# A change to a kernel

A Trainium2 kernel in raw Bass. Each change is traced through the code before it is run; then its result is given, and at the end why.

## The inputs

From the reference program:

~~~python
kernel_name = 'mk_macaron_d1_jaxref_r8_602ba0'
_drawn_inputs = setup_inputs
def setup_inputs(seed: int=0):
    np.random.seed(seed)
    _w = jnp.asarray
    def _L0_attn_setup():
        import jax, jax.numpy as jnp
        import numpy as np
        N_EMBD = 128
        N_HEAD = 16
        HEAD_DIM = N_EMBD // N_HEAD
        LATENT_DIM = N_EMBD // 2
        B, T = (4, 256)
        key = jax.random.key(seed)
        ks = jax.random.split(key, 5)
        def init(k, fan_in, fan_out):
            bound = 1.0 / np.sqrt(fan_in)
            return jax.random.uniform(k, (fan_in, fan_out), jnp.float32, -bound, bound)
        return {'x': jax.random.normal(ks[0], (B, T, N_EMBD), jnp.float32), 'Wc_down': init(ks[1], N_EMBD, LATENT_DIM), 'Wq_up': init(ks[2], LATENT_DIM, N_EMBD), 'Wkv_up': init(ks[3], LATENT_DIM, 2 * HEAD_DIM), 'Wc_proj': init(ks[4], N_EMBD, N_EMBD)}
    _L0_attn_in = _L0_attn_setup()
    def _L0_ffn_setup():
        import jax, jax.numpy as jnp
        import numpy as np
        B, N, D = (4, 256, 128)
        SPARSITY = 0.01
        key = jax.random.key(seed)
        k1, k2, k3 = jax.random.split(key, 3)
        x = jax.random.normal(k1, (B, N, D), dtype=jnp.float32)
        spatial = jax.random.normal(k2, (D, D), dtype=jnp.float32) * 0.02
        freq = jnp.fft.fft(spatial, axis=-1)
        k = int(D * SPARSITY)
        mag = jnp.abs(freq)
        kth = jax.lax.top_k(mag, k)[0][:, -1:]
        w_sparse = jnp.where(mag >= kth, freq, 0.0 + 0j)
        bias = jax.random.normal(k3, (D,), dtype=jnp.float32) * 0.01
        return {'x': x, 'w_freq_real': jnp.real(w_sparse).astype(jnp.float32), 'w_freq_imag': jnp.imag(w_sparse).astype(jnp.float32), 'bias': bias}
    _L0_ffn_in = _L0_ffn_setup()
    _d = {'L0_attn_x': _L0_attn_in['x'], 'L0_attn_Wc_down': _L0_attn_in['Wc_down'], 'L0_attn_Wq_up': _L0_attn_in['Wq_up'], 'L0_attn_Wkv_up': _L0_attn_in['Wkv_up'], 'L0_attn_Wc_proj': _L0_attn_in['Wc_proj'], 'L0_ffn_w_freq_real': _L0_ffn_in['w_freq_real'], 'L0_ffn_w_freq_imag': _L0_ffn_in['w_freq_imag'], 'L0_ffn_bias': _L0_ffn_in['bias']}
    _x0 = _d['L0_attn_x']
    _d['L0_attn_x'] = jax.random.normal(jax.random.fold_in(jax.random.key(seed), 1), (4, 1024, 128), dtype=_x0.dtype)
    del _x0
    return _d
def setup_inputs(seed=0):
    import zlib
    import numpy as np
    out = dict(_drawn_inputs(seed))
    spreads = {}
    factors = {'L0_attn_Wc_down': 4.031,
     'L0_attn_Wq_up': 8.0,
     'L0_attn_Wkv_up': 3.8,
     'L0_attn_Wc_proj': 3.942,
     'L0_ffn_bias': 6.128}
    for name, (base, spread) in spreads.items():
        noise = np.random.default_rng([zlib.crc32(name.encode()), seed]).standard_normal(out[name].shape)
        drawn = base * np.exp(spread * noise) if base else spread * noise
        out[name] = jnp.asarray(drawn.astype(out[name].dtype))
    for name, factor in factors.items():
        out[name] = (out[name] * factor).astype(out[name].dtype)
    return out
~~~

## The kernel

This version passes the check below.

~~~python
from contextlib import ExitStack
import numpy as np
import concourse.bass as bass
from concourse import mybir
B, T, D = 4, 1024, 128
HEADS, HD, LATENT = 16, 8, 64
P = 128
BLK = 512
BLOCKS = B * T // BLK
TILES = BLK // P
GH = 4
GROUPS = HEADS // GH
UNITS = B * GROUPS
BODIES = UNITS // 2
PARTS = 3
ROWS = PARTS * PARTS * HD
ROWS_ALL = 96
NT = T // P
TAIL_S1 = 6
PROBS = 4
LEAD = 12
PRO_AHEAD, EPI_BEHIND = 3, 2
PAUSES = {"proj": 2, "ffn": 2, "q": 2, "kv": 1}
POST_TICKS, JOB_TICKS = 1, 2
EPS = 1e-5
RSQRT_BITS = float(0x5F3759DF)
SCALE = 1.0 / float(np.sqrt(HD))
HIDE = -1e38
C_ID, C_COS, C_SIN, C_NSIN, C_CAUSAL, C_ALL = 0, 128, 256, 384, 512, 640
def constants():
    c = np.zeros((P, C_ALL), np.float64)
    j = np.arange(P)
    turn = 2 * np.pi * (np.outer(j, j) % P) / P
    c[:, C_ID:C_ID + P] = np.eye(P)
    c[:, C_COS:C_COS + P] = np.cos(turn)
    c[:, C_SIN:C_SIN + P] = np.sin(turn)
    c[:, C_NSIN:C_NSIN + P] = -np.sin(turn)
    c[:, C_CAUSAL:C_CAUSAL + P] = np.where(j[:, None] > j[None, :], HIDE, 0.0)
    return c.astype(np.float32)
def sweep1_tiles():
    out = []
    for tb in range(NT):
        keys = P * (tb + 1)
        for lo in range(0, keys, 512):
            width = min(512, keys - lo)
            heads = min(512 // width, GH // 2 if tb == 0 else GH)
            out += [(tb, lo, width, h, heads, lo + width == keys) for h in range(0, GH, heads)]
    return out
S1 = sweep1_tiles()
N1 = len(S1)
S1_BANKS = 3
assert N1 % S1_BANKS == 0 and LEAD % S1_BANKS == 0
def s1_cost(tile):
    return 67 + tile[2] * tile[4] / 0.96
def groups_of(k):
    out = []
    for c in range(2):
        for i in range(4 * c + 4):
            first = max(0, P * i - 512 * c)
            out.append((k, c, i, 512 - first, first))
    return out
DVE_COST = {"ln1a": 2000, "ln1b": 600, "ln2b": 600, "ln3b": 600, "ffn": 3200, "proj": 3200, "ffn3": 600,
            "q": 1400, "kv": 1000, "sel": 600, "mT": 250, "max": 800}
def body_schedule(pro, epi, s1_units):
    s1 = [(u, n) for u, lo, hi in s1_units for n in range(lo, hi)]
    done = {n: u for n, (u, t) in enumerate(s1) if t == N1 - 1}
    groups = groups_of(0) + groups_of(1)
    jobs = [(5, "sel00"), (14, "sel01"), (18, "sel10")]
    dos = []
    if pro:
        dos += [(1, "ln1a"), (4, "ln1b"), (10, "ln2b")]
        jobs += [(5, "zT"), (6, "ffn"), (11, "z2T"), (12, "q"), (14, "kv"), (16, "kT")]
    if epi:
        dos += [(12, "ln3b")]
        jobs += [(7, "yT"), (8, "proj"), (13, "z3T"), (15, "ffn3")]
    jobs, dos = sorted(jobs), sorted(dos)
    def cost(name):
        return DVE_COST.get(name[:3] if name[:3] == "sel" else name[:2] if name[:2] == "mT" else name, 0)
    total = 2 * sum(s1_cost(t) for t in S1) + sum(cost(n) for _, n in jobs + dos) + 2 * (
        DVE_COST["max"] + DVE_COST["mT"])
    work = sum(g[3] for g in groups)
    out, at, n_s1, n_st, spent = [], 0, 0, 0, 0.0
    tail = TAIL_S1 if len(s1_units) > 1 else 0
    running, since, pause = None, 0, 0
    def emit(kind, name):
        nonlocal spent
        out.append((kind, name))
        if kind != "job":
            spent += cost(name)
    for s, g in enumerate(groups):
        w = g[3]
        per = 1 if w > 256 else 2
        tiles = [(s, n_st + n, n * per, per) for n in range(GH // per)]
        n_st += len(tiles)
        for n, t in enumerate(tiles):
            out.append(("st", g, t))
            since += 1
            if running and since >= POST_TICKS:
                emit("post", running)
                pause = PAUSES.get(running, 0)
                running, since = None, 0
            elif not running and since >= JOB_TICKS + pause and jobs and jobs[0][0] <= s:
                due = [j for j in jobs if j[0] <= s]
                first = next((j for j in due if j[1][:2] in ("mT", "se")), due[0])
                jobs.remove(first)
                running, since = first[1], 0
                emit("job", running)
            upto = (at + w * (n + 1) / len(tiles)) / work * total
            while n_s1 < len(s1) - tail and spent < upto:
                out.append(("s1", n_s1, s1[n_s1]))
                spent += s1_cost(S1[s1[n_s1][1]])
                if n_s1 in done:
                    out.append(("max", done[n_s1]))
                    spent += DVE_COST["max"]
                    jobs.insert(0, (s, f"mT{done[n_s1]}"))
                    since, pause = min(since, JOB_TICKS - 5), 0
                n_s1 += 1
        at += w
        if s and s % 2 == 0:
            out += [("pv", s - 2, groups[s - 2]), ("pv", s - 1, groups[s - 1])]
        while dos and dos[0][0] <= s:
            emit("do", dos.pop(0)[1])
    if running:
        emit("post", running)
    last = [("s1", n, s1[n]) for n in range(n_s1, len(s1))]
    assert not any(n in done for n in range(n_s1, len(s1))) and not jobs and not dos
    out += last[:3] + [("pv", n, groups[n]) for n in range(len(groups) - 2, len(groups))] + last[3:5]
    out += [("job", "sel11"), ("post", "sel11")] + last[5:]
    return out
def macaron_program(nc, x, w_down, w_q, w_kv, w_proj, w_real, w_imag, bias, consts, out):
    f32, bf16 = mybir.dt.float32, mybir.dt.bfloat16
    i32 = mybir.dt.int32
    ALU, ACT, AX = mybir.AluOpType, mybir.ActivationFunctionType, mybir.AxisListType
    x_blk = x.rearrange("b (h n p) c -> (b h) p n c", n=TILES, p=P)
    out_blk = out.rearrange("b (h n p) c -> (b h) p n c", n=TILES, p=P)
    def dram(name, shape, dt):
        return nc.dram_tensor(name, shape, dt, kind="Internal").ap()
    q_dram = dram("q_parts_dram", [B, GROUPS, PARTS, HD * GH, T], bf16)
    k_dram = dram("k_rows_dram", [B, PARTS, PARTS, HD, T], bf16)
    v_dram = dram("v_dram", [B, P, T // P, 32], f32)
    x1_dram = dram("x1_dram", [BLOCKS, P, TILES * D], f32)
    y_dram = dram("y_dram", [B, T, D], f32)
    y_blk = y_dram.rearrange("b (h n p) c -> (b h) p n c", n=TILES, p=P)
    ctx = ExitStack()
    with ctx:
        def sb(name, shape, dt=f32):
            return ctx.enter_context(nc.sbuf_tensor(name, shape, dt))
        def bank(name):
            return ctx.enter_context(nc.psum_tensor(name, [P, 512], f32))
        def sem(name):
            return ctx.enter_context(nc.semaphore(name))
        const = sb("const", [P, C_ALL])
        ident, cos, sin, nsin = (const[:, c:c + P] for c in (C_ID, C_COS, C_SIN, C_NSIN))
        ident16 = sb("ident16", [P, P], bf16)
        causal16 = sb("causal16", [P, P], bf16)
        wr, wi = sb("wr", [P, D]), sb("wi", [P, D])
        wd, wq, wkv = sb("wd", [P, LATENT]), sb("wq", [LATENT, D]), sb("wkv", [LATENT, 2 * HD])
        wp = sb("wp", [P, D])
        bias_half = sb("bias_half", [P, D])
        bias_in = sb("bias_in", [P, D])
        ab = sb("ab", [P, 2 * D])
        mask_in = sb("mask_in", [P, 2 * P])
        m_half = sb("m_half", [P, D])
        wdT = sb("wdT", [LATENT, P])
        w_dq, w_dkv = sb("w_dq", [P, D]), sb("w_dkv", [P, 2 * HD])
        q1 = sb("q1", [ROWS_ALL, 2, GH, T], bf16)
        q2 = sb("q2", [ROWS_ALL, 2, GH, T], bf16)
        k1 = sb("k1", [ROWS_ALL, 2, T], bf16)
        k2 = sb("k2", [ROWS_ALL, 2, T], bf16)
        v1 = sb("v1", [P, 2, T // P, 32])
        probs = sb("probs", [P, PROBS, GH, 512])
        o_sb = sb("o_sb", [P, 512])
        rec = sb("rec", [P, TILES, GH])
        y_sb = sb("y_sb", [P, 2, T // P, GH * HD])
        mx = sb("mx", [P, 2, GH, NT])
        mx_pair = sb("mx_pair", [P, 2, 2, GH, NT // 2])
        m_rest = sb("m_rest", [P, GH * NT])
        m_parts = sb("m_parts", [P, PARTS, GH * NT], bf16)
        mT = sb("mT", [PARTS * GH * NT, P], bf16)
        def twice(name, shape, dt=f32):
            return [sb(f"{name}{m}", shape, dt) for m in range(2)]
        x_sb, xb, x1, z1, z2 = (twice(n, [P, TILES, D]) for n in ("x_sb", "xb", "x1", "z1", "z2"))
        z1T, z2T = twice("z1T", [P, BLK]), twice("z2T", [P, BLK])
        q_parts, q_rest = twice("q_parts", [P, PARTS, BLK], bf16), twice("q_rest", [P, BLK])
        k_cols, k_rest = twice("k_cols", [P, TILES, PARTS, HD], bf16), twice("k_rest", [P, TILES, HD])
        k_parts = twice("k_parts", [PARTS * HD, BLK], bf16)
        v_out = twice("v_out", [P, TILES, 32])
        y_last = twice("y_last", [P, TILES, D])
        x1_in, x2, x2b, z3, out_sb = (
            twice(n, [P, TILES, D]) for n in ("x1_in", "x2", "x2b", "z3", "out_sb"))
        y_in = sb("y_in", [P, TILES, D])
        yT, z3T = twice("yT", [P, BLK]), twice("z3T", [P, BLK])
        stats, mv, rstd, var_eps, guess_bits, newton = {}, {}, {}, {}, {}, {}
        for n in (1, 2, 3):
            for m in range(2):
                stats[n, m], mv[n, m] = sb(f"stats{n}{m}", [P, TILES, 6]), sb(f"mv{n}{m}", [P, TILES, 2])
                rstd[n, m], var_eps[n, m] = sb(f"rstd{n}{m}", [P, TILES]), sb(f"var_eps{n}{m}", [P, TILES])
                guess_bits[n, m] = sb(f"guess_bits{n}{m}", [P, TILES], i32)
                newton[n, m] = sb(f"newton{n}{m}", [P, 2, TILES])
        cell = sb("cell", [P, 2])
        dve_dot, act_dot = sb("dve_dot", [1, 64]), sb("act_dot", [1, 64])
        st = [bank(f"st{n}") for n in range(3)]
        s1p = [bank(f"s1p{n}") for n in range(3)]
        o_ps = bank("o_ps")
        misc = bank("misc")
        misc_of = [misc, o_ps]
        (init_done, x1_ready, q_ready, k_ready, v_ready, pro_stored, out_ready, out_stored,
         y_ready, y_stored, mT_ready) = (sem(n) for n in (
             "init_done", "x1_ready", "q_ready", "k_ready", "v_ready", "pro_stored", "out_ready",
             "out_stored", "y_ready", "y_stored", "mT_ready"))
        w_loaded, wp_loaded, z_ready, m_ready, s1_free, kc_ready = (sem(n) for n in (
            "w_loaded", "wp_loaded", "z_ready", "m_ready", "s1_free", "kc_ready"))
        misc_free = [sem(f"misc_free{n}") for n in range(2)]
        s1_loaded = [sem(f"s1_loaded{n}") for n in range(2)]
        s2_loaded = [sem(f"s2_loaded{n}") for n in range(2)]
        exp_done, o_taken = sem("exp_done"), sem("o_taken")
        misc_act, st_ready, pv_done, act_start, act_chain = (sem(n) for n in (
            "misc_act", "st_ready", "pv_done", "act_start", "act_chain"))
        misc_dve, s1_ready, xb_ready, x2b_ready, q1_ready, chain = (
            sem(n) for n in ("misc_dve", "s1_ready", "xb_ready",
                             "x2b_ready", "q1_ready", "chain"))
        dve_start, bias_loaded = sem("dve_start"), sem("bias_loaded")
        x_loaded = [sem(f"x_loaded{n}") for n in range(2)]
        x1_loaded = [sem(f"x1_loaded{n}") for n in range(2)]
        y_loaded = sem("y_loaded")
        x_seen, x2_seen, q2_ready = (sem(n) for n in ("x_seen", "x2_seen", "q2_ready"))
        mv_ready, rstd_ready, pool_chain = sem("mv_ready"), sem("rstd_ready"), sem("pool_chain")
        block = ctx.enter_context(nc.Block())
        def counter():
            counts = {}
            def seen(s, n=1):
                key = s.name
                counts[key] = (s, counts.get(key, (s, 0))[1] + n)
                return counts[key][1]
            return seen
        BODY_KINDS = [
            (0, 2, True, False, [(1, LEAD, N1), (2, 0, N1), (3, 0, LEAD)], 2),
            (2, 5, True, True, [(1, LEAD, N1), (2, 0, N1), (3, 0, LEAD)], 2),
            (5, 6, False, True, [(1, LEAD, N1), (2, 0, N1), (3, 0, LEAD)], 2),
            (6, 7, False, True, [(1, LEAD, N1), (2, 0, N1), (3, 0, LEAD)], 1),
            (7, 8, False, True, [(1, LEAD, N1)], 0),
        ]
        def run_bodies(body):
            for first, end, pro, epi, s1_units, loads in BODY_KINDS:
                schedule = body_schedule(pro, epi, s1_units)
                for i in range(first, end):
                    body(i, pro, epi, schedule, loads)
        def ahead_schedule():
            out = [("do", "ln1a"), ("do", "ln1b"), ("job", "zT"), ("post", "zT"), ("job", "ffn"), ("post", "ffn")]
            todo = [("do", "ln2b")]
            for name in ("z2T", "q", "kv", "kT"):
                todo += [("job", name), ("post", name)]
            tiles = [(0, n) for n in range(N1)] + [(1, n) for n in range(LEAD)]
            for n, (u, t) in enumerate(tiles):
                out.append(("s1", n, (u, t)))
                if n == N1 - 1:
                    out += [("max", 0)]
                if n == N1 + 4:
                    out += [("job", "mT0"), ("post", "mT0")]
                if n % 4 == 3 and todo:
                    out.append(todo.pop(0))
            return out + todo
        PRO_PAIR = ["ln1a", "ln1b", "zT", "ffn", "ln2b", "z2T", "q", "kv", "kT"]
        EPI_PAIR = ["y_lastT", "proj", "ln3b", "z3T", "ffn3"]
        JOBS = {"zT", "ffn", "z2T", "q", "kv", "kT", "y_lastT", "proj", "z3T", "ffn3"}
        @block.sync
        def _(sp):
            seen = counter()
            def load_x(j, m=0):
                sp.dma_start(x_sb[m][:, :, :], x_blk[bass.ds(j, 1)].rearrange("o p n c -> p (o n) c")
                             ).then_inc(x_loaded[m], 16)
            def store_x1(j, m=0):
                sp.wait_ge(x1_ready, seen(x1_ready))
                sp.dma_start(x1_dram[bass.ds(j, 1)].rearrange("o p f -> (o p) f"),
                             x1[m][:, :, :].rearrange("p n c -> p (n c)")).then_inc(pro_stored, 16)
            def store_q(j, m=0):
                sp.wait_ge(q_ready, seen(q_ready))
                for a in range(PARTS):
                    sp.dma_start(
                        q_dram[bass.ds(j // 2, 1), :, a, :, bass.ds((j % 2) * BLK, BLK)]
                        .rearrange("o g r t -> (o g) r t"), q_parts[m][:, a, :]).then_inc(pro_stored, 16)
            def store_k(j, m=0):
                sp.wait_ge(k_ready, seen(k_ready))
                for a in range(PARTS):
                    sp.dma_start(k_dram[bass.ds(j // 2, 1), :, a, :, bass.ds((j % 2) * BLK, BLK)]
                                 .rearrange("o b r t -> (o b) r t"), k_parts[m][:, :]).then_inc(pro_stored, 16)
            def store_v(j, m=0):
                sp.wait_ge(v_ready, seen(v_ready))
                sp.dma_start(v_dram[bass.ds(j // 2, 1), :, bass.ds((j % 2) * TILES, TILES), :]
                             .rearrange("o p n c -> (o p) n c"), v_out[m][:, :, :]).then_inc(pro_stored, 16)
            def load_q(dst, half, m, done):
                src = q_dram[bass.ds(half // 2, 1), bass.ds((half % 2) * 2 + m, 1)]
                sp.dma_start(dst[0:ROWS, m, :, :].rearrange("p h t -> p (h t)"),
                             src.rearrange("o g a (d h) t -> (o g a d) (h t)", h=GH).unsqueeze(0)
                             .broadcast_to([PARTS, PARTS * HD, GH * T])).then_inc(done, 16)
            def load_k(dst, m, half, done):
                sp.dma_start(dst[0:ROWS, m, :],
                             k_dram[bass.ds(half // 2, 1)].rearrange("o b a r t -> (o b a r) t")
                             ).then_inc(done, 16)
            def load_sweep1(half, m):
                load_q(q1, half, m, s1_loaded[m])
                load_k(k1, m, half, s1_loaded[m])
            def load_sweep2(half, m):
                load_q(q2, half, m, s2_loaded[m])
                load_k(k2, m, half, s2_loaded[m])
                load_v(half, m)
            def load_v(half, m):
                sp.dma_start(v1[:, m, :, :].rearrange("p n c -> p (n c)"),
                             v_dram[bass.ds(half // 2, 1)].rearrange("o p n c -> (o p) (n c)")
                             ).then_inc(s2_loaded[m], 16)
            def max_rows(m):
                sp.wait_ge(mT_ready, seen(mT_ready))
                sp.dma_start(q2[ROWS:ROWS + PARTS, m, :, :].rearrange("a h t -> a (h t)"), mT[:, :]
                             ).then_inc(s2_loaded[m], 16)
            def store_y(half, m):
                sp.dma_start(
                    y_dram[bass.ds(half // 2, 1), :, bass.ds((half % 2) * 64 + 32 * m, 32)]
                    .rearrange("o (n p) c -> p (o n) c", p=P), y_sb[:, m, :, :]).then_inc(y_stored, 16)
            def load_y(j):
                sp.dma_start(y_in[:, :, :], y_blk[bass.ds(j, 1)].rearrange("o p n c -> p (o n) c")
                             ).then_inc(y_loaded, 16)
            def load_x1(j, m=0):
                sp.dma_start(x1_in[m][:, :, :].rearrange("p n c -> p (n c)"),
                             x1_dram[bass.ds(j, 1)].rearrange("o p f -> (o p) f")).then_inc(x1_loaded[m], 16)
            def store_out(j, m=0):
                sp.wait_ge(out_ready, seen(out_ready))
                sp.dma_start(out_blk[bass.ds(j, 1)].rearrange("o p n c -> p (o n) c"), out_sb[m][:, :, :]
                             ).then_inc(out_stored, 16)
            load_x(0, 0)
            sp.dma_start(bias_in[:, :], bias.unsqueeze(0).broadcast_to([P, D])).then_inc(bias_loaded, 16)
            load_x(1, 1)
            for dst, src in ((wr[:, :], w_real), (wi[:, :], w_imag), (const[:, :], consts),
                             (wd[:, :], w_down), (wq[:, :], w_q), (wkv[:, :], w_kv)):
                sp.dma_start(dst, src).then_inc(w_loaded, 16)
            sp.dma_start(cell[:, :], consts[:, 0:2]).then_inc(act_start, 16)
            sp.dma_start(mask_in[:, 0:P], consts[:, C_ID:C_ID + P]).then_inc(dve_start, 16)
            sp.dma_start(mask_in[:, P:2 * P], consts[:, C_CAUSAL:C_CAUSAL + P]).then_inc(dve_start, 16)
            sp.dma_start(wp[:, :], w_proj).then_inc(wp_loaded, 16)
            for m in range(2):
                store_x1(m, m)
            load_x(2)
            for m in range(2):
                store_q(m, m)
            sp.wait_ge(init_done, seen(init_done, 2))
            for m in range(2):
                store_k(m, m)
            for m in range(2):
                store_v(m, m)
            sp.wait_ge(pro_stored, seen(pro_stored, 2 * 8 * 16))
            load_q(q1, 0, 0, s1_loaded[0])
            load_k(k1, 0, 0, s1_loaded[0])
            sp.wait_ge(s1_loaded[0], 32)
            load_q(q1, 0, 1, s1_loaded[1])
            load_k(k1, 1, 0, s1_loaded[1])
            for m in range(2):
                load_q(q2, 0, m, s2_loaded[m])
                load_k(k2, m, 0, s2_loaded[m])
            for m in range(2):
                load_v(0, m)
            store_x1(2)
            max_rows(0)
            load_sweep1(1, 0)
            store_q(2)
            load_x(3)
            store_v(2)
            store_k(2)
            sp.wait_ge(pro_stored, seen(pro_stored, 128))
            def body(i, pro, epi, schedule, loads):
                to_dram = loads >= 2
                if epi:
                    load_y(i - EPI_BEHIND)
                    load_x1(i - EPI_BEHIND)
                max_rows(1)
                if loads >= 1:
                    load_sweep1(i + 1, 1)
                if pro:
                    store_x1(i + PRO_AHEAD)
                if epi:
                    store_out(i - EPI_BEHIND)
                if loads == 0:
                    for m in range(2):
                        load_x1(BLOCKS - 2 + m, m)
                if pro:
                    store_q(i + PRO_AHEAD)
                    if i + PRO_AHEAD + 1 < BLOCKS:
                        load_x(i + PRO_AHEAD + 1)
                sp.wait_ge(y_ready, seen(y_ready))
                if to_dram:
                    store_y(i, 0)
                if loads >= 1:
                    load_sweep2(i + 1, 0)
                if pro:
                    store_v(i + PRO_AHEAD)
                    store_k(i + PRO_AHEAD)
                if to_dram:
                    sp.wait_ge(y_stored, seen(y_stored, 16))
                if loads >= 1:
                    max_rows(0)
                if pro:
                    sp.wait_ge(pro_stored, seen(pro_stored, 128))
                if loads >= 2:
                    load_sweep1(i + 2, 0)
                if epi:
                    sp.wait_ge(out_stored, seen(out_stored, 16))
                sp.wait_ge(y_ready, seen(y_ready))
                if to_dram:
                    store_y(i, 1)
                if loads >= 1:
                    load_sweep2(i + 1, 1)
                if to_dram:
                    sp.wait_ge(y_stored, seen(y_stored, 16))
            run_bodies(body)
            for m in range(2):
                store_out(BLOCKS - 2 + m, m)
            sp.wait_ge(out_stored, seen(out_stored, 32))
        @block.tensor
        def _(pe):
            seen = counter()
            mm = nc.tensor.matmul
            pe.wait_ge(w_loaded, seen(w_loaded, 6 * 16))
            mm(misc[:, 0:P], wr[:, :], cos, start=True, stop=False)
            mm(misc[:, 0:P], wi[:, :], sin, start=False, stop=True)
            mm(misc[:, P:2 * P], wi[:, :], cos, start=True, stop=False)
            mm(misc[:, P:2 * P], wr[:, :], nsin, start=False, stop=True)
            nc.tensor.transpose(misc[0:LATENT, 2 * P:3 * P], wd[:, :], ident).then_inc(misc_dve, 1)
            pe.wait_ge(misc_free[0], seen(misc_free[0]))
            mm(misc[:, 0:P], ab[:, 0:P], cos, start=True, stop=False)
            mm(misc[:, 0:P], ab[:, P:2 * P], nsin, start=False, stop=True)
            mm(misc[:, P:2 * P], wdT[:, :], wq[:, :], start=True, stop=True)
            mm(misc[:, 2 * P:2 * P + 2 * HD], wdT[:, :], wkv[:, :], start=True, stop=True
               ).then_inc(misc_dve, 1)
            pe.wait_ge(misc_free[0], seen(misc_free[0]))
            def transposes(src, m, done):
                for n in range(TILES):
                    last = nc.tensor.transpose(misc_of[m][:, n * P:(n + 1) * P], src[:, n, :], ident)
                last.then_inc(done, 1)
            def by_tile(lhs, rhs, width, m, done):
                for n in range(TILES):
                    last = mm(misc_of[m][:, n * width:(n + 1) * width], lhs[:, n * P:(n + 1) * P], rhs,
                              start=True, stop=True)
                last.then_inc(done, 1)
            in_use = [False, False]
            copies = [0]
            def o_copied(upto):
                if upto > copies[0]:
                    pe.wait_ge(o_taken, seen(o_taken, upto - copies[0]))
                    copies[0] = upto
            def free(m=0):
                if in_use[m]:
                    pe.wait_ge(misc_free[m], seen(misc_free[m]))
                in_use[m] = False
            def job(name, m=0):
                free(m)
                in_use[m] = True
                if name in ("zT", "z2T", "z3T"):
                    pe.wait_ge(z_ready, seen(z_ready))
                    transposes({"zT": z1, "z2T": z2, "z3T": z3}[name][m], m, misc_act)
                elif name == "yT":
                    pe.wait_ge(y_loaded, seen(y_loaded, 16))
                    transposes(y_in, m, misc_act)
                elif name == "y_lastT":
                    transposes(y_last[m], m, misc_act)
                elif name == "ffn":
                    by_tile(z1T[m], m_half[:, :], D, m, misc_dve)
                elif name == "ffn3":
                    by_tile(z3T[m], m_half[:, :], D, m, misc_dve)
                elif name == "proj":
                    by_tile(yT[m], wp[:, :], D, m, misc_dve)
                elif name == "q":
                    mm(misc_of[m][:, :], w_dq[:, :], z2T[m][:, :], start=True, stop=True
                       ).then_inc(misc_act, 1)
                elif name == "kv":
                    by_tile(z2T[m], w_dkv[:, :], 2 * HD, m, misc_act)
                elif name == "kT":
                    pe.wait_ge(kc_ready, seen(kc_ready))
                    for n in range(TILES):
                        last = nc.tensor.transpose(
                            misc_of[m][:, :].bitcast(bf16)[0:PARTS * HD, n * P:(n + 1) * P],
                            k_cols[m][:, n, :, :].rearrange("p a d -> p (a d)"), ident16[:, :])
                    last.then_inc(misc_act, 1)
                elif name[:2] == "mT":
                    pe.wait_ge(m_ready, seen(m_ready))
                    nc.tensor.transpose(misc[:, 0:64].bitcast(bf16)[0:PARTS * GH * NT, :],
                                        m_parts[:, :, :].rearrange("p a n -> p (a n)"), ident16[:, :]
                                        ).then_inc(misc_dve, 1)
                elif name[:3] == "sel":
                    o_copied(2 * int(name[3]) + int(name[4]) + 1)
                    for n in range(TILES):
                        last = nc.tensor.transpose(misc[:, n * P:(n + 1) * P],
                                                   o_sb[:, n * P:(n + 1) * P], ident)
                    last.then_inc(misc_dve, 1)
            def sweep1(n, u, t):
                tb, lo, width, h0, heads, diagonal = S1[t]
                m = u % 2
                if t == 0:
                    pe.wait_ge(s1_loaded[m], seen(s1_loaded[m], 32))
                pe.wait_ge(s1_free, seen(s1_free))
                ps = s1p[n % 3]
                for e in range(heads):
                    last = mm(ps[:, e * width:(e + 1) * width], q1[:, m, h0 + e, P * tb:P * tb + P],
                              k1[:, m, lo:lo + width], start=True, stop=not diagonal)
                    if diagonal:
                        last = mm(ps[:, (e + 1) * width - P:(e + 1) * width], causal16[:, :],
                                  ident16[:, :], start=False, stop=True)
                last.then_inc(s1_ready, 1)
            def in_pairs(names):
                for name in names:
                    for m in range(2):
                        if name in JOBS:
                            job(name, m)
                free(0)
                free(1)
            in_pairs(PRO_PAIR)
            pe.wait_ge(wp_loaded, 16)
            pe.sem_inc(s1_free, 3)
            for item in ahead_schedule():
                if item[0] == "s1":
                    sweep1(item[1], *item[2])
                elif item[0] == "job":
                    job(item[1])
            def body(i, pro, epi, schedule, loads):
                group_of = [item[2][0] for item in schedule if item[0] == "st"]
                exps = 0
                copies[0] = 0
                for item in schedule:
                    if item[0] == "st":
                        _, (k, c, ki, w, first), (s, n, h0, per) = item
                        if c == 0 and ki == 0 and h0 == 0:
                            pe.wait_ge(s2_loaded[k], seen(s2_loaded[k], 64))
                        if n - 2 > exps:
                            pe.wait_ge(exp_done, seen(exp_done, n - 2 - exps))
                            exps = n - 2
                        for e in range(per):
                            last = mm(st[n % 3][:, e * w:(e + 1) * w], k2[:, k, P * ki:P * ki + P],
                                      q2[:, k, h0 + e, 512 * c + first:512 * c + 512],
                                      start=True, stop=ki < 4 * c)
                            if ki >= 4 * c:
                                last = mm(st[n % 3][:, e * w:e * w + P], ident16[:, :], causal16[:, :],
                                          start=False, stop=True)
                        last.then_inc(st_ready, 1)
                    elif item[0] == "s1":
                        sweep1(item[1], *item[2])
                    elif item[0] == "pv":
                        _, s, (k, c, ki, w, first) = item
                        upto = sum(g <= s for g in group_of)
                        if upto > exps:
                            pe.wait_ge(exp_done, seen(exp_done, upto - exps))
                            exps = upto
                        if ki == 0:
                            o_copied(2 * k + c)
                        for h in range(GH):
                            last = mm(o_ps[32 * h:32 * h + 32, first:512], v1[:, k, ki, :],
                                      probs[:, s % PROBS, h, 0:w], start=(ki == 0), stop=(ki == 4 * c + 3))
                        last.then_inc(pv_done, 1)
                    elif item[0] == "job":
                        job(item[1])
            run_bodies(body)
            in_pairs(EPI_PAIR)
        @block.scalar
        def _(act):
            seen = counter()
            copy = nc.scalar.copy
            act.wait_ge(act_start, seen(act_start, 16))
            dots = [0]
            def dot(s):
                dots[0] = (dots[0] + 1) % 64
                copy(act_dot[:, dots[0]:dots[0] + 1], cell[0:1, 0:1]).then_inc(s, 1)
            def zeros(t):
                copy(t[64:96, :, :, :].rearrange("p m h t -> p (m h t)"),
                     cell[64:96, 0:1].broadcast_to([32, 2 * GH * T])).then_inc(act_chain, 1)
                act.wait_ge(act_chain, seen(act_chain))
            zeros(q2)
            def post(name, m=0):
                bank_ = misc_of[m]
                if name in ("zT", "z2T", "z3T", "yT", "y_lastT"):
                    act.wait_ge(misc_act, seen(misc_act))
                    dst = {"zT": z1T, "z2T": z2T, "z3T": z3T, "yT": yT, "y_lastT": yT}[name][m]
                    copy(dst[:, :], bank_[:, :]).then_inc(misc_free[m], 1)
                elif name == "q":
                    act.wait_ge(misc_act, seen(misc_act))
                    copy(q_parts[m][:, 0, :], bank_[:, :]).then_inc(q1_ready, 1)
                elif name == "kv":
                    act.wait_ge(misc_act, seen(misc_act))
                    copy(v_out[m][:, :, 0:HD],
                         bank_[:, 0:TILES * 2 * HD].rearrange("p (n c) -> p n c", c=2 * HD)[:, :, HD:]
                         ).then_inc(q1_ready, 1)
                    dot(v_ready)
                elif name == "kT":
                    act.wait_ge(misc_act, seen(misc_act))
                    copy(k_parts[m][:, :], bank_[:, :].bitcast(bf16)[0:PARTS * HD, 0:BLK]
                         ).then_inc(misc_free[m], 1)
                    dot(k_ready)
            for name in PRO_PAIR:
                for m in range(2):
                    post(name, m)
                if name == "zT":
                    zeros(q1)
                    dot(init_done)
            for item in ahead_schedule():
                if item[0] == "post":
                    post(item[1])
            act.sem_inc(pv_done, PROBS)
            def body(i, pro, epi, schedule, loads):
                for item in schedule:
                    if item[0] == "st":
                        _, (k, c, ki, w, first), (s, n, h0, per) = item
                        if h0 == 0:
                            act.wait_ge(pv_done, 24 * i + s + 1)
                        act.wait_ge(st_ready, seen(st_ready))
                        nc.scalar.activation(
                            probs[:, s % PROBS, h0:h0 + per, 0:w],
                            st[n % 3][:, 0:per * w].rearrange("p (e w) -> p e w", e=per),
                            ACT.Exp, scale=SCALE).then_inc(exp_done, 1)
                    elif item[0] == "pv":
                        _, s, (k, c, ki, w, first) = item
                        if ki == 4 * c + 3:
                            act.wait_ge(pv_done, 24 * i + s + 1 + PROBS)
                            copy(o_sb[:, :], o_ps[:, :]).then_inc(o_taken, 1)
                    elif item[0] == "post":
                        post(item[1])
            run_bodies(body)
            for name in EPI_PAIR:
                for m in range(2):
                    post(name, m)
        @block.vector
        def _(dve):
            seen = counter()
            v = nc.vector
            def linked(ins):
                ins.then_inc(chain, 1)
                dve.wait_ge(chain, seen(chain))
            dots = [0]
            def dot(s):
                dots[0] = (dots[0] + 1) % 64
                v.memset(dve_dot[:, dots[0]:dots[0] + 1], 0.0).then_inc(s, 1)
            def statistics(src, ln, first_done, second_done):
                for n in range(TILES):
                    ins = v.bn_stats(stats[ln][:, n, :], src[:, n, :])
                    if n == 0 and first_done is not None:
                        ins.then_inc(first_done, 1)
                    if n == 1 and second_done is not None:
                        ins.then_inc(second_done, 1)
                linked(ins)
                for n in range(TILES):
                    ins = v.bn_aggr(mv[ln][:, n, :], stats[ln][:, n, :])
                linked(ins)
                linked(v.tensor_scalar(var_eps[ln][:, :], mv[ln][:, :, 1], EPS, None, ALU.add))
                linked(v.tensor_scalar(guess_bits[ln][:, :], var_eps[ln][:, :].bitcast(i32), 1, None,
                                       ALU.logical_shift_right))
                v.tensor_scalar(rstd[ln][:, :].bitcast(i32), guess_bits[ln][:, :], -1.0, RSQRT_BITS,
                                ALU.mult, ALU.add).then_inc(mv_ready, 1)
            def normalise(src, dst, ln):
                dve.wait_ge(rstd_ready, seen(rstd_ready))
                for n in range(TILES):
                    ins = v.tensor_scalar(dst[:, n, :], src[:, n, :], mv[ln][:, n, 0:1],
                                          rstd[ln][:, n:n + 1], ALU.subtract, ALU.mult)
                ins.then_inc(z_ready, 1)
            def flat(t):
                return t[:, :, :].rearrange("p n c -> p (n c)")
            def do(name, m=0):
                if name == "ln1a":
                    dve.wait_ge(x_loaded[m], seen(x_loaded[m], 16))
                    statistics(x_sb[m], (1, m), x_seen, None)
                elif name == "ln1b":
                    normalise(x_sb[m], z1[m], (1, m))
                elif name == "ln2b":
                    normalise(x1[m], z2[m], (2, m))
                elif name == "ln3b":
                    normalise(x2[m], z3[m], (3, m))
            def post(name, m=0, last_body=None):
                bank_ = misc_of[m]
                if name == "ffn":
                    dve.wait_ge(xb_ready, seen(xb_ready))
                    dve.wait_ge(misc_dve, seen(misc_dve))
                    linked(v.tensor_tensor(flat(x1[m]), bank_[:, :], flat(xb[m]), ALU.add))
                    statistics(x1[m], (2, m), misc_free[m], x1_ready)
                elif name == "q":
                    dve.wait_ge(q1_ready, seen(q1_ready))
                    linked(v.tensor_tensor(q_rest[m][:, :], bank_[:, :], q_parts[m][:, 0, :], ALU.subtract))
                    v.tensor_copy(q_parts[m][:, 1, :], q_rest[m][:, :]).then_inc(q2_ready, 1)
                    dot(misc_free[m])
                elif name == "kv":
                    dve.wait_ge(q1_ready, seen(q1_ready))
                    k_ps = bank_[:, 0:TILES * 2 * HD].rearrange("p (n c) -> p n c", c=2 * HD)[:, :, 0:HD]
                    linked(v.tensor_copy(k_cols[m][:, :, 0, :], k_ps))
                    linked(v.tensor_tensor(k_rest[m][:, :, :], k_ps, k_cols[m][:, :, 0, :], ALU.subtract))
                    dot(misc_free[m])
                    linked(v.tensor_copy(k_cols[m][:, :, 1, :], k_rest[m][:, :, :]))
                    v.tensor_tensor(k_cols[m][:, :, 2, :], k_rest[m][:, :, :], k_cols[m][:, :, 1, :],
                                    ALU.subtract).then_inc(kc_ready, 1)
                elif name == "proj":
                    dve.wait_ge(x1_loaded[m], seen(x1_loaded[m], 16))
                    dve.wait_ge(misc_dve, seen(misc_dve))
                    linked(v.tensor_tensor(flat(x2[m]), bank_[:, :], flat(x1_in[m]), ALU.add))
                    statistics(x2[m], (3, m), misc_free[m], x2_seen)
                elif name == "ffn3":
                    dve.wait_ge(x2b_ready, seen(x2b_ready))
                    dve.wait_ge(misc_dve, seen(misc_dve))
                    v.tensor_tensor(flat(out_sb[m]), bank_[:, :], flat(x2b[m]), ALU.add
                                    ).then_inc(misc_free[m], 1)
                    dot(out_ready)
                elif name[:2] == "mT":
                    dve.wait_ge(misc_dve, seen(misc_dve))
                    v.tensor_copy(mT[:, :], misc[:, 0:64].bitcast(bf16)[0:PARTS * GH * NT, :]
                                  ).then_inc(misc_free[m], 1)
                    dot(mT_ready)
                elif name[:3] == "sel":
                    k, c = int(name[3]), int(name[4])
                    dve.wait_ge(misc_dve, seen(misc_dve))
                    sums = misc[:, :].rearrange("p (n h e) -> p n h e", n=TILES, h=GH)
                    linked(v.reciprocal(rec[:, :, :], sums[:, :, :, HD]))
                    dst = y_sb[:, k, TILES * c:TILES * c + TILES, :]
                    if last_body is not None:
                        group = 2 * (last_body % 2) + k
                        dst = y_last[c][:, :, GH * HD * group:GH * HD * (group + 1)]
                    v.tensor_tensor(
                        dst.rearrange("p n (h d) -> p n h d", h=GH),
                        sums[:, :, :, 0:HD], rec[:, :, :].unsqueeze(3).broadcast_to([P, TILES, GH, HD]),
                        ALU.mult).then_inc(misc_free[m], 1)
                    if c == 1:
                        dot(y_ready)
            def sweep1_max(n, u, t):
                tb, lo, width, h0, heads, diagonal = S1[t]
                dst = mx[:, u % 2, h0:h0 + heads, tb] if tb < NT // 2 else (
                    mx_pair[:, u % 2, lo // 512, h0:h0 + heads, tb - NT // 2])
                dve.wait_ge(s1_ready, seen(s1_ready))
                v.tensor_reduce(dst, s1p[n % 3][:, 0:heads * width].rearrange("p (e w) -> p e w", e=heads),
                                axis=AX.X, op=ALU.max).then_inc(s1_free, 1)
            def max_parts(u):
                m = u % 2
                dot(chain)
                dve.wait_ge(chain, seen(chain))
                linked(v.tensor_tensor(mx[:, m, :, NT // 2:], mx_pair[:, m, 0, :, :],
                                       mx_pair[:, m, 1, :, :], ALU.max))
                largest = mx[:, m, :, :].rearrange("p h n -> p (h n)")
                linked(v.tensor_scalar(m_parts[:, 0, :], largest, -1.0, None, ALU.mult))
                linked(v.scalar_tensor_tensor(m_rest[:, :], largest, -1.0, m_parts[:, 0, :],
                                              ALU.mult, ALU.subtract))
                linked(v.tensor_copy(m_parts[:, 1, :], m_rest[:, :]))
                v.tensor_tensor(m_parts[:, 2, :], m_rest[:, :], m_parts[:, 1, :], ALU.subtract
                                ).then_inc(m_ready, 1)
            def take(item, last_body=None):
                if item[0] == "s1":
                    sweep1_max(item[1], *item[2])
                elif item[0] == "max":
                    max_parts(item[1])
                elif item[0] == "do":
                    do(item[1])
                elif item[0] == "post":
                    post(item[1], last_body=last_body)
            dve.wait_ge(bias_loaded, seen(bias_loaded, 16))
            linked(v.tensor_scalar(bias_half[:, :], bias_in[:, :], 0.5, None, ALU.mult))
            for m in range(2):
                do("ln1a", m)
            v.memset(v_out[0][:, :, :], 0.0)
            linked(v.memset(v_out[1][:, :, :], 0.0))
            v.memset(v_out[0][:, :, HD:HD + 1], 1.0)
            v.memset(v_out[1][:, :, HD:HD + 1], 1.0)
            dve.wait_ge(misc_dve, seen(misc_dve))
            v.tensor_copy(ab[:, :], misc[:, 0:2 * P])
            v.tensor_copy(wdT[:, :], misc[0:LATENT, 2 * P:3 * P]).then_inc(misc_free[0], 1)
            for m in range(2):
                do("ln1b", m)
            dve.wait_ge(misc_dve, seen(misc_dve))
            v.tensor_scalar(m_half[:, :], misc[:, 0:P], 0.5 / D, None, ALU.mult)
            v.tensor_copy(w_dq[:, :].rearrange("p (g d h) -> p g d h", g=GROUPS, d=HD),
                          misc[:, P:2 * P].rearrange("p (g h d) -> p g d h", g=GROUPS, d=HD))
            v.tensor_copy(w_dkv[:, :], misc[:, 2 * P:2 * P + 2 * HD]).then_inc(misc_free[0], 1)
            v.memset(k1[64:96, :, :], 0.0)
            v.memset(k2[64:96, :, :], 1.0)
            dve.wait_ge(dve_start, seen(dve_start, 32))
            v.tensor_copy(ident16[:, :], mask_in[:, 0:P])
            linked(v.tensor_copy(causal16[:, :], mask_in[:, P:2 * P]))
            dot(init_done)
            for name in PRO_PAIR[2:]:
                for m in range(2):
                    do(name, m)
                    post(name, m)
            for item in ahead_schedule():
                take(item)
            def body(i, pro, epi, schedule, loads):
                for item in schedule:
                    take(item, i if loads < 2 else None)
            run_bodies(body)
            for name in EPI_PAIR:
                for m in range(2):
                    do(name, m)
                    post(name, m)
        @block.gpsimd
        def _(pool):
            seen = counter()
            g = nc.gpsimd
            def flat(t):
                return t[:, :, :].rearrange("p n c -> p (n c)")
            def with_bias(dst, src, ready):
                g.tensor_tensor(dst[:, :, :], src[:, :, :],
                                bias_half[:, :].unsqueeze(1).broadcast_to([P, TILES, D]), ALU.add
                                ).then_inc(ready, 1)
            def inverse_deviation(ln):
                pool.wait_ge(mv_ready, seen(mv_ready))
                a, b = newton[ln][:, 0, :], newton[ln][:, 1, :]
                for n in range(3):
                    if n:
                        pool.wait_ge(pool_chain, seen(pool_chain))
                    g.tensor_tensor(a, rstd[ln][:, :], rstd[ln][:, :], ALU.mult).then_inc(pool_chain, 1)
                    pool.wait_ge(pool_chain, seen(pool_chain))
                    g.tensor_tensor(b, a, var_eps[ln][:, :], ALU.mult).then_inc(pool_chain, 1)
                    pool.wait_ge(pool_chain, seen(pool_chain))
                    g.tensor_scalar(a, b, -0.5, 1.5, ALU.mult, ALU.add).then_inc(pool_chain, 1)
                    pool.wait_ge(pool_chain, seen(pool_chain))
                    g.tensor_tensor(rstd[ln][:, :], rstd[ln][:, :], a, ALU.mult
                                    ).then_inc(rstd_ready if n == 2 else pool_chain, 1)
            def work(name, m=0):
                if name == "ln1a":
                    pool.wait_ge(x_seen, seen(x_seen))
                    with_bias(xb[m], x_sb[m], xb_ready)
                    inverse_deviation((1, m))
                elif name == "ffn":
                    inverse_deviation((2, m))
                elif name == "q":
                    pool.wait_ge(q2_ready, seen(q2_ready))
                    g.tensor_tensor(q_parts[m][:, 2, :], q_rest[m][:, :], q_parts[m][:, 1, :], ALU.subtract
                                    ).then_inc(q_ready, 1)
                elif name == "proj":
                    pool.wait_ge(x2_seen, seen(x2_seen))
                    with_bias(x2b[m], x2[m], x2b_ready)
                    inverse_deviation((3, m))
            for name in PRO_PAIR:
                for m in range(2):
                    work(name, m)
            for item in ahead_schedule():
                if item[0] in ("do", "post"):
                    work(item[1])
            def body(i, pro, epi, schedule, loads):
                for item in schedule:
                    if item[0] in ("do", "post"):
                        work(item[1])
            run_bodies(body)
            for name in EPI_PAIR:
                for m in range(2):
                    work(name, m)
def kernel(L0_attn_x, L0_attn_Wc_down, L0_attn_Wq_up, L0_attn_Wkv_up, L0_attn_Wc_proj,
           L0_ffn_w_freq_real, L0_ffn_w_freq_imag, L0_ffn_bias):
    import concourse.bacc as bacc
    from concourse.bass_utils import run_bass_kernel_spmd
    nc = bacc.Bacc("TRN2", target_bir_lowering=False, num_devices=1)
    given = dict(x=L0_attn_x, w_down=L0_attn_Wc_down, w_q=L0_attn_Wq_up, w_kv=L0_attn_Wkv_up,
                 w_proj=L0_attn_Wc_proj, w_real=L0_ffn_w_freq_real, w_imag=L0_ffn_w_freq_imag,
                 bias=L0_ffn_bias, consts=constants())
    arrays, args = {}, []
    for name, a in given.items():
        a = np.ascontiguousarray(a)
        arrays[f"in_{name}"] = a
        args.append(nc.dram_tensor(f"in_{name}", a.shape, mybir.dt.from_np(a.dtype),
                                   kind="ExternalInput").ap())
    args.append(nc.dram_tensor("out", (B, T, D), mybir.dt.float32, kind="ExternalOutput").ap())
    macaron_program(nc, *args)
    r = run_bass_kernel_spmd(nc, [arrays], core_ids=[0])
    return r.results[0]["out"]
~~~

## The check

Each version is built for the chip and then run in the instruction-level simulator with its race detector on. The run must end, and the outputs must be finite and agree with the reference within bounds. A version can fail by a data race, a semaphore race, a deadlock, NaN or inf, wrong values, a read of memory that it has not written, or a refusal by the build. The simulator fills memory that was never written with NaN and refuses most reads of bytes that still belong to an earlier tile.

## Change 1, to the kernel above

~~~diff
--- before.py
+++ after.py
@@ -26,7 +26,8 @@
 RSQRT_BITS = float(0x5F3759DF)
 SCALE = 1.0 / float(np.sqrt(HD))
 HIDE = -1e38
-C_ID, C_COS, C_SIN, C_NSIN, C_CAUSAL, C_ALL = 0, 128, 256, 384, 512, 640
+LOWEST = -3e38
+C_ID, C_COS, C_SIN, C_NSIN, C_CAUSAL, C_HIDE, C_ALL = 0, 128, 256, 384, 512, 640, 768
 def constants():
     c = np.zeros((P, C_ALL), np.float64)
     j = np.arange(P)
@@ -36,6 +37,7 @@
     c[:, C_SIN:C_SIN + P] = np.sin(turn)
     c[:, C_NSIN:C_NSIN + P] = -np.sin(turn)
     c[:, C_CAUSAL:C_CAUSAL + P] = np.where(j[:, None] > j[None, :], HIDE, 0.0)
+    c[:, C_HIDE:C_HIDE + P] = np.where(j[:, None] < j[None, :], HIDE, 0.0)
     return c.astype(np.float32)
 def sweep1_tiles():
     out = []
@@ -153,6 +155,7 @@
         ident, cos, sin, nsin = (const[:, c:c + P] for c in (C_ID, C_COS, C_SIN, C_NSIN))
         ident16 = sb("ident16", [P, P], bf16)
         causal16 = sb("causal16", [P, P], bf16)
+        hide, masked = sb("hide", [P, BLK]), sb("masked", [P, 3, BLK])
         wr, wi = sb("wr", [P, D]), sb("wi", [P, D])
         wd, wq, wkv = sb("wd", [P, LATENT]), sb("wq", [LATENT, D]), sb("wkv", [LATENT, 2 * HD])
         wp = sb("wp", [P, D])
@@ -498,8 +501,9 @@
                 ps = s1p[n % 3]
                 for e in range(heads):
                     last = mm(ps[:, e * width:(e + 1) * width], q1[:, m, h0 + e, P * tb:P * tb + P],
-                              k1[:, m, lo:lo + width], start=True, stop=not diagonal)
-                    if diagonal:
+                              k1[:, m, lo:lo + width], start=True,
+                              stop=not diagonal or heads == 1)
+                    if diagonal and heads > 1:
                         last = mm(ps[:, (e + 1) * width - P:(e + 1) * width], causal16[:, :],
                                   ident16[:, :], start=False, stop=True)
                 last.then_inc(s1_ready, 1)
@@ -724,8 +728,12 @@
                 dst = mx[:, u % 2, h0:h0 + heads, tb] if tb < NT // 2 else (
                     mx_pair[:, u % 2, lo // 512, h0:h0 + heads, tb - NT // 2])
                 dve.wait_ge(s1_ready, seen(s1_ready))
-                v.tensor_reduce(dst, s1p[n % 3][:, 0:heads * width].rearrange("p (e w) -> p e w", e=heads),
-                                axis=AX.X, op=ALU.max).then_inc(s1_free, 1)
+                if diagonal and heads == 1:
+                    v.tensor_tensor_reduce(masked[:, n % 3, 0:width], s1p[n % 3][:, 0:width], hide[:, BLK - width:BLK],
+                                           1.0, LOWEST, ALU.add, ALU.max, dst).then_inc(s1_free, 1)
+                else:
+                    v.tensor_reduce(dst, s1p[n % 3][:, 0:heads * width].rearrange("p (e w) -> p e w", e=heads),
+                                    axis=AX.X, op=ALU.max).then_inc(s1_free, 1)
             def max_parts(u):
                 m = u % 2
                 dot(chain)
@@ -767,9 +775,12 @@
                           misc[:, P:2 * P].rearrange("p (g h d) -> p g d h", g=GROUPS, d=HD))
             v.tensor_copy(w_dkv[:, :], misc[:, 2 * P:2 * P + 2 * HD]).then_inc(misc_free[0], 1)
             v.memset(k1[64:96, :, :], 0.0)
+            v.memset(hide[:, 0:BLK - P], 0.0)
             v.memset(k2[64:96, :, :], 1.0)
             dve.wait_ge(dve_start, seen(dve_start, 32))
             v.tensor_copy(ident16[:, :], mask_in[:, 0:P])
+            dve.wait_ge(w_loaded, 6 * 16)
+            v.tensor_copy(hide[:, BLK - P:BLK], const[:, C_HIDE:C_HIDE + P])
             linked(v.tensor_copy(causal16[:, :], mask_in[:, P:2 * P]))
             dot(init_done)
             for name in PRO_PAIR[2:]:
~~~

### Trace

1. The hunks in order.
 - Constants: `LOWEST = -3e38` is new, and `C_HIDE` = 640 with `C_ALL` = 768 widens `const` and the `consts` input.
 - `constants()`: columns 640..767 receive HIDE where row < column.
 - New SBUF tensors: `hide` [128, 512] f32 and `masked` [128, 3, 512] f32.
 - PE `sweep1`: for diagonal tiles with one head, the mask matmul is dropped and the score matmul gets `stop=True`.
 - DVE `sweep1_max`: those tiles use `tensor_tensor_reduce` with `hide`, writing `masked` slot n % 3 and `dst`, and incrementing `s1_free`.
 - DVE setup: a memset of `hide[:, 0:384]`, a wait on `w_loaded` for 96, and a copy of `const[:, 640:768]` into `hide[:, 384:512]`.

2. Constant layout. `const = sb("const", [P, C_ALL])` and `np.zeros((P, C_ALL))` both follow `C_ALL`, and the DRAM input takes `a.shape` = (128, 768). The load `(const[:, :], consts)` has matching shapes. The other readers, `consts[:, 0:2]`, `C_ID` and `C_CAUSAL`, keep their offsets. Closed.

3. Space. Bytes per partition before the change:
 - `const` through `w_dkv`: 10,112.
 - q1/q2 32,768, k1/k2 8,192, v1 2,048, `probs` 32,768, `o_sb` 2,048, `rec` 64 and `y_sb` 2,048 bring it to 90,048.
 - The max buffers add 1,088, giving 91,136.
 - The prologue pairs (20,480 + 8,192 + 6,144 + 4,096 + 640 + 2,048 + 1,024) bring it to 133,760.
 - `y_last`, the epilogue pairs, `y_in`, `yT`/`z3T`, statistics, `cell` and dots bring it to about 170,344.
 The change adds 512 + 2,048 + 6,144 = 8,704, so about 179,048. The Trainium skill's SBUF page gives about 208 KiB usable, 212,992 bytes. The slack is over 30 KiB.

4. Which tiles take the new path?
 - tb=0: width 128, 2 heads, old path.
 - tb=1: width 256, 2 heads, old path.
 - tb=2: width 384, 1 head, 4 tiles, new.
 - tb=3: width 512, 1 head, 4 tiles, new.
 - tb=4: lo=0 has one head but is not diagonal; lo=512 has width 128 and 4 heads. Both old.
 - tb=5: lo=512 has width 256 and 2 heads, old.
 - tb=6: lo=512 has width 384 and 1 head, new.
 - tb=7: lo=512 has width 512 and 1 head, new.
 The sum is 2+2+4+4+5+6+8+8 = 39 = N1, and 39 % 3 = 0. PE and DVE both test `diagonal` together with `heads` against 1, so no tile is masked twice or left unmasked.

5. Is the mask transposed? The old mask matmul computes causal16.T @ ident16, so out[query m, key n] = causal16[n, m], which is HIDE where n > m. The new one is `np.where(j[:, None] < j[None, :], HIDE, 0.0)`, with query on the partition and key on the column: HIDE where query < key. The two conditions are identical.

6. Does the mask land on the right columns? The slice `hide[:, BLK - width:BLK]` for width 384 is 128..511, which is zeros for 256 columns and then the mask for 128. For width 512 it is 0..511, with the mask on the last 128. The old mask covered `(e + 1) * width - P:(e + 1) * width`, the same last 128 with e=0. Correct.

7. Arithmetic. The operands are add, scale 1.0, seed -3e38, then max. -3e38 lies inside fp32 range, and score - 1e38 stays finite. Each query row keeps at least its own diagonal key, so the seed and the hidden entries never win. The unmasked values gain +0.0, leaving the maxima as before. The `masked` values are finite as well.

8. Operand legality. in0 is a PSUM bank slice, in1 is SBUF `hide`, and both outputs are SBUF f32. The PSUM page of the Trainium skill permits at most one tensor input from PSUM, and there is exactly one. The hang rule needs two SBUF tensor inputs in different quadrants; here there is one SBUF tensor input, and everything starts at partition 0. `dst` for tb=2 is `mx[:, m, h0:h0+1, 2]`, shape [128, 1]; for tb=6 it is `mx_pair[:, m, 1, h0:h0+1, 2]`, also [128, 1], which suits an accumulator output. The Trainium skill does not say the builder's argument order. Reading it as out, in0, in1, scale, seed, op0, op1, accumulator fits every argument given, but this remains the residual risk.

9. Who writes `hide` first? `v.memset(hide[:, 0:BLK - P], 0.0)` covers 0..383 and the copy covers 384..511, so every column is written. Both precede `linked(v.tensor_copy(causal16...))` on the same engine. That link waits for a later Vector instruction to complete, and Vector's queue is strict FIFO. The first reader is in `ahead_schedule`, after many more linked operations. Initialised and ordered.

10. Is `const` loaded at the copy? SP queues six loads on `w_loaded`, each +16, for a total of 96, and nothing increments it afterwards. `dve.wait_ge(w_loaded, 6 * 16)` therefore needs all six complete, so a partial mixture of increments cannot satisfy it. SP issues them before its first wait, so there is no cycle. DVE has also already passed a `misc_dve` wait which PE fed only after its own wait for 96. PE's reads of `const` are reads beside a read.

11. Does `masked` reuse race? Tile g on PE waits for `s1_free` >= g+1. With the initial 3, this requires DVE reductions 0..g-3 finished. Only then does `s1_ready` reach g+1 for DVE. The write of slot g % 3 is thus ordered behind the write by g-3. The local n resets per body, but the lengths are 51 ahead, 27+39+12 = 78 in full bodies and 27 in the last, all divisible by 3. Slot and bank phase persist. Nothing reads `masked`.

12. PSUM bank and `s1_free`. The new instruction still carries `.then_inc(s1_free, 1)`, one per tile, so the first trip, tile 3 and the last tile count as before. The Vector page says an accumulator operation is a main part and an accumulator read. The increment signals the instruction's completion, by which time the bank has been read. PE's `last` for one-head tiles is now the score matmul, which carries `s1_ready`. `start=True` on it clears the bank's `has_written` bits, not its data, and overwrites the tile's own columns without needing a second matmul.

13. Is `dst` visible to `max_parts`? The last tile of a unit (tb=7, h=3) is now an accumulator output. `dot(chain)` puts a further Vector memset behind it, and `dve.wait_ge(chain, seen(chain))` waits for that memset before the `mx_pair` read. In a strict FIFO engine the accumulator write comes before that completion. The next unit writing the same half m is u+2, behind the reads of u in program order and with further semaphore waits between. Closed.

14. Weighing. Values, columns, initialisation, counts and space all close. The riskiest new access is the `masked` slot write, closed by `pe.wait_ge(s1_free, seen(s1_free))` together with the `s1_ready` wait. Beside it stands the immediate use of accumulator results in `max_parts`, closed by `dot(chain)` and its wait. What is left is a possible builder or simulator rule on `tensor_tensor_reduce`. The forecast is a pass.

Verdict before the run: it passes the check (chance of passing: 88 in 100).

### Result

The version passed the check.

## Why change 1 passed

A near version failed with a data race:

~~~text
RaceCondition: Single-core race (core 0)
WRITE(masked) without proper synchronization with prior op WRITE(masked) which is DVE instruction #131, but this WRITE is only synchronized with DVE instructions through #125.
Prior Instruction I-7267 : DVE TENSOR_TENSOR_REDUCE_ADD_MAX wait:S[s1_ready]>=5 out=[dt.float32@masked_set:[[512, 128], [1, 384]], dt.float32@mx_set+2:[[64, 128], [8, 1]]] in=[dt.float32@s1p1_set:[[512, 128], [1, 384]], dt.float32@hide_set+128:[[512, 128], [1, 384]], -300000000000000000000000000000000000000, 1] isa_opcode=174 verify=True op_name=TENSOR_TENSOR_REDUCE_ADD_MAX rd1_en=True subdim=0 shape=CustomDveShape.TTSS imm2=0.0 row=1 perf_max=0 stateful=False 
[cut]
~~~

From that version to this one:

~~~diff
--- before.py
+++ after.py
@@ -156,5 +156,5 @@
         ident16 = sb("ident16", [P, P], bf16)
         causal16 = sb("causal16", [P, P], bf16)
-        hide, masked = sb("hide", [P, BLK]), sb("masked", [P, BLK])
+        hide, masked = sb("hide", [P, BLK]), sb("masked", [P, 3, BLK])
         wr, wi = sb("wr", [P, D]), sb("wi", [P, D])
         wd, wq, wkv = sb("wd", [P, LATENT]), sb("wq", [LATENT, D]), sb("wkv", [LATENT, 2 * HD])
@@ -730,5 +730,5 @@
                 dve.wait_ge(s1_ready, seen(s1_ready))
                 if diagonal and heads == 1:
-                    v.tensor_tensor_reduce(masked[:, 0:width], s1p[n % 3][:, 0:width], hide[:, BLK - width:BLK],
+                    v.tensor_tensor_reduce(masked[:, n % 3, 0:width], s1p[n % 3][:, 0:width], hide[:, BLK - width:BLK],
                                            1.0, LOWEST, ALU.add, ALU.max, dst).then_inc(s1_free, 1)
                 else:
~~~

The scratch output `masked` is the easiest place to break. Nothing reads it, but every new `tensor_tensor_reduce` writes it, and consecutive ones have no completion wait on each other. The rule comes from the message: a DVE write must be synchronized with the earlier write of the same bytes, also when both are DVE instructions.

What DVE does wait for is `s1_ready`. PE raises it for tile g after `pe.wait_ge(s1_free, seen(s1_free))` at g+1. With `pe.sem_inc(s1_free, 3)`, that proves reductions 0 to g-3 finished. `masked[:, n % 3, 0:width]` gives each slot exactly that distance. The stream lengths 51, 78 and 27 are multiples of 3, so the phase holds across bodies.

The near version wrote `masked[:, 0:width]` for every diagonal tile with one head. Its message names a prior write with `wait:S[s1_ready]>=5`, input `s1p1_set` and width 384: tile 4, the first of tb=2. The later write is likely tile 5, whose wait vouches only for reductions through tile 2. That fits "only synchronized with DVE instructions through #125" against #131. The cut text does not print the second instruction. Slots 1 and 2 keep tiles 4 and 5 apart here.

The trace in hindsight. The forecast was right. Step 11 decided it: it set the reuse distance of `masked` against the three credits of `s1_free` and checked the phase over 51, 78 and 27 tiles. The counts of 39 tiles, 179,048 bytes and the `w_loaded` total of 96 all recount. Step 8 guessed the argument order of `tensor_tensor_reduce`. The message prints PSUM and `hide` as inputs, the seed and 1 as immediates, and `masked` and `mx` as outputs, which agrees. The pass settles that doubt and the builder doubt of step 14 for this checker. A run on a chip is not run.

To carry over. When a reduction gains a discarded elementwise output, treat that scratch as a written buffer: compare its reuse distance with how far back the instruction's semaphore wait proves earlier writes on the same engine complete, and check that slot phase survives loop boundaries.
